# A change to a kernel

A Trainium2 kernel in raw Bass. Each change is traced through the code before it is run; then its result is given, and at the end why.

## The inputs

From the reference program:

~~~python
kernel_name = 'mk_adj_ffn_d1_adj_r2_f2d2fd'
~~~

The reference program's inputs, by name, type and shape:

~~~text
x: float32 [10000, 128]
adj: float32 [10000, 10000]
L0_gnn_item_feat: float32 [10000, 128]
L0_gnn_W_item: float32 [128, 128]
L0_gnn_b_item: float32 [128]
L0_gnn_W_user: float32 [128, 128]
L0_gnn_b_user: float32 [128]
L0_ffn_W_ih: float32 [512, 128]
L0_ffn_W_hh: float32 [512, 128]
L0_ffn_b_ih: float32 [512]
L0_ffn_b_hh: float32 [512]
L0_ffn_W_lin: float32 [2, 128]
L0_ffn_b_lin: float32 [2]
L0_ffn_fw_att: float32 [1, 128]
L0_ffn_bw_att: float32 [1, 128]
~~~

## The kernel

This version passes the check below. Parts that the changes do not touch are left out, as marked.

~~~python
from contextlib import ExitStack
import concourse.bass as bass
from concourse import mybir
P = 128
N = 10000
HID = 128
NB = 20
BW = N // NB
CH = N // P
TAIL = N - CH * P
STACK = (0, 32, 64)
STACKED = STACK[-1] + TAIL
PIECES = 20
# ... lines 14 to 16 left out
RAW = 4
CUT = 4
HALF = 2
HALVES = 2 * PIECES
LAST = PIECES - 1
assert PIECES % RAW == 0 and HALVES % CUT == 0 and SIZES[LAST] < MAXC == 2 * HALF
SUB = 4
SW = BW // SUB
HB = BW // 2
# ... lines 26 to 29 left out
K = 250
L = N // K
W = L
STEPS = W + L
KG = K // 2
HL = L // 2
PAIRS = L // 2
SLOTS = K + 1
XC = 256
ROW = XC + 2
WHOLE = BW // L
assert BW - WHOLE * L == HL
OUTS = 25
OW = N // OUTS
# ... lines 44 to 49 stand in the diff
T_BANK = (4, 5)
D_BANK = (6, 7)
# ... lines 52 to 61 stand in the diff
    f32 = mybir.dt.float32
    f32r = mybir.dt.float32r
    i32 = mybir.dt.int32
    ALU = mybir.AluOpType
    ACT = mybir.ActivationFunctionType
    ds = bass.ds
    x1_dram = nc.dram_tensor("x1_copy", (P, N), f32).ap()
    ctx = ExitStack()
    with ctx:
# ... lines 71 to 76 left out
        u = sb("u", [P, L * SLOTS])
        centre = sb("centre", [P, P])
        ident = sb("ident", [P, P])
# ... lines 80 to 85 left out
        bu = sb("bu", [P, 1])
        wx = sb("wx", [P, 4 * HID])
        wx_hi = sb("wx_hi", [P, 4 * HID], f32r)
        wx_lo = sb("wx_lo", [P, 4 * HID], f32r)
        wh = sb("wh", [P, 4 * HID])
# ... lines 91 to 103 left out
        wd = sb("wd", [P, HID])
# ... lines 105 to 113 left out
        xb = sb("xb", [P, 2, BW], f32, first)
        v = sb("v", [P, BW], f32, first)
        normed = sb("normed", [P, SUB * HID], f32, first)
# ... lines 117 to 119 left out
        rl = un_bb[:, 0:BW]
        moments = sb("moments", [SW, SUB, 6], f32, first)
# ... lines 122 to 126 left out
        rstd = sb("rstd", [SW, SUB], f32, first)
        shift_rows = sb("shift_rows", [SW, SUB], f32, first)
# ... lines 129 to 131 left out
        psG = pb("psG", [P, 2, 512], first)
        psT = pb("psT", [P, SUB * HID], first)
        psV = pb("psV", [P, 512], first)
# ... lines 135 to 137 left out
        u_hi = sb("u_hi", [P, L * ROW], f32r)
        u_lo = sb("u_lo", [P, L * ROW], f32r)
        hist = sb("hist", [P, L, K])
        C = sb("C", [P, K])
        go = sb("go", [P, 2, 2 * KG])
# ... lines 143 to 168 left out
        psZ = pb("psZ", [P, 8, 512])
# ... lines 170 to 183 left out
        halves_done = sem("halves_done")
# ... lines 185 to 187 left out
        prep = sem("prep")
# ... lines 189 to 198 left out
        ln_moments = sem("ln_moments")
# ... lines 200 to 203 left out
        ln_scale = sem("ln_scale")
        ln_normed = sem("ln_normed")
        ln_back = sem("ln_back")
        u_ready = sem("u_ready")
        x1_back = sem("x1_back")
        end_relu = sem("end_relu")
        end_x1 = sem("end_x1")
        end_rows = sem("end_rows")
        end_normed_a = sem("end_normed_a")
        end_normed_v = sem("end_normed_v")
        end_back = [sem("end_back0"), sem("end_back1")]
        end_u01 = sem("end_u01")
        end_u_a = sem("end_u_a")
        end_u_v = sem("end_u_v")
        special = sem("special")
        pads = sem("pads")
        hi2_ready = sem("hi2_ready")
        lo2_ready = sem("lo2_ready")
        z0_ready = [sem("z0_a"), sem("z0_b")]
        z1_ready = [sem("z1_a"), sem("z1_b")]
        t0_ready = [sem("t0_a"), sem("t0_b")]
        t1_ready = [sem("t1_a"), sem("t1_b")]
        parts = [sem("parts_a"), sem("parts_b")]
        c_ready = [sem("c_a"), sem("c_b")]
        th_ready = [sem("th_a"), sem("th_b")]
# ... lines 229 to 274 left out
        def steps_view():
            return u[:, :].rearrange("p (l s) -> p s l", s=SLOTS)
# ... lines 277 to 291 left out
        def zb(g, bank, par):
            return psZ[:, 2 * par + bank, :].rearrange("p (q s) -> p q s", s=XC)[:, :, g * KG:(g + 1) * KG]
# ... lines 294 to 297 left out
        def tb(g, j, n=1):
            return psZ[:, T_BANK[g], j * KG:(j + n) * KG]
        def group(t, g):
            return t[:, g * KG:(g + 1) * KG]
        block = ctx.enter_context(nc.Block())
        @block.sync
        def _(sp):
# ... lines 305 to 308 left out
            def load_block(j, wait=True, move=True, prefetch=True, items={}):
                for r in range(PIECES):
                    for h in range(2):
                        landed = raw_in[2 * (r % RAW) + h]
                        n, at = half_cols(r, h)
# ... lines 314 to 356 left out
        def _(pool):
# ... lines 358 to 375 left out
            for at in STACK:
                pool.tensor_copy(item_tail[:, at:at + TAIL], u[:, L + CH * P:L + N]).then_inc(item_tail_ready, 1)
            with nc.gpsimd.Fori(1, 2 * NB - 1) as m:
                inv_std(m)
            pool.wait_ge(u_ready, 1)
            pool.tensor_copy(by_step(0, HL, 0, 1), by_step(HL, L, 1, 2)).then_inc(special, 1)
            pool.tensor_copy(by_step(HL, L, 0, 1), by_step(0, HL, 2, 3)).then_inc(special, 1)
            inv_std(2 * NB - 1)
            pool.wait_ge(end_u_v, 1)
            pool.tensor_copy(u_head[:, :], by_step(0, L, 1, 2)).then_inc(special, 1)
            pool.memset(run[:, 0, 0, :], 0.0).then_inc(run_ready, 1)
            pool.memset(cum_head[:, 0:1], 0.0).then_inc(head_x, 1)
            pool.wait_ge(special, 3)
# ... lines 389 to 392 left out
            def move_special(a, b, s):
                for t in (u_hi, u_lo):
                    pool.tensor_copy(slot(t, a, a + HL, 1), slot(t, b, b + HL, s)).then_inc(special, 1)
# ... lines 396 to 398 left out
            pool.wait_ge(z1_ready[0], HL + 1)
            move_special(0, HL, 2)
            pool.wait_ge(z1_ready[0], 2 * HL + 1)
# ... lines 402 to 405 left out
            pool.tensor_copy(x1[:, HL:L], x1[:, 2 * L:2 * L + HL]).then_inc(head_x, 1)
            pool.wait_ge(h_ready[0], W)
            pool.wait_ge(h_ready[1], W)
            pool.tensor_copy(cap_h[:, 2:K - 1], hist[:, L - 1, 3:K]).then_inc(cap_h_ready, 1)
# ... lines 410 to 413 left out
            def write_y(i, par):
                rows = y[:, :].rearrange("p (k l) -> p l k", l=L)[:, ds(2 * i, 2), :]
                pool.tensor_tensor(rows, own[:, par, :, :], run_c[:, par, :, :], ALU.add).then_inc(y_ready, 1)
            def sums(i, par, reset=False):
# ... lines 418 to 430 left out
                rows = x1[:, :].rearrange("p (k l) -> p l k", l=L)[:, ds(2 * i, 2), :]
                pool.tensor_tensor(own[:, par, :, :], hist[:, ds(2 * i, 2), :], rows, ALU.add).then_inc(base_ready, 1)
# ... lines 433 to 442 left out
            pool.wait_ge(h_ready[0], W + HL)
            pool.tensor_copy(cap_h[:, 1:2], hist[:, HL - 1, 0:1]).then_inc(cap_h_ready, 1)
            pool.tensor_copy(cap_h[:, 0:1], hist[:, HL - 1, 2:3]).then_inc(cap_h_ready, 1)
# ... lines 446 to 462 left out
        def _(act):
            act.dma_start(wi[:, :], w_itemT).then_inc(wi_in, 16)
            act.dma_start(bi_row[:, :], b_item[0:1, :]).then_inc(bi_in, 16)
            act.dma_start(xb[:, 0, :], xT[:, cols(0)]).then_inc(x_in[0], 16)
            act.dma_start(wu[:, :], w_userT).then_inc(wu_in, 16)
            act.dma_start(bu[:, :], b_user).then_inc(wu_in, 16)
            act.wait_ge(const_ready, 7)
            nc.scalar.activation(normed[0:1, 0:1], ones[0:1, 0:1], ACT.Copy)
            def late_loads(r):
                if r == 0:
                    act.dma_start(wx[:, :], w_ihT).then_inc(wx_in, 16)
# ... lines 474 to 476 left out
                if r == 2:
                    act.dma_start(xb[:, 1, :], xT[:, cols(1)]).then_inc(x_in[1], 16)
                if r == 4:
                    act.dma_start(wh[:, :], w_hhT).then_inc(w_in, 16)
                if r == 6:
                    act.dma_start(wl[:, :], w_linT).then_inc(w_in, 16)
                if r == 7:
                    act.dma_start(bl[:, :], b_lin[0:1, :].to_broadcast([P, 2])).then_inc(w_in, 16)
# ... lines 485 to 488 left out
            def relu(j):
                act.wait_ge(halves_done, HALVES * (j + 1))
                nc.scalar.activation(rl[:, :], psG[:, j % 2, 0:BW], ACT.Relu, bias=bu[:, 0:1])\
                    .then_inc(relu_done, 1)
            def normalise(m):
                act.wait_ge(ln_scale, m + 1)
                for s in range(SUB):
                    last = nc.scalar.activation(normed[0:SW, s * HID:(s + 1) * HID], psT[0:SW, s * HID:(s + 1) * HID],
                                                ACT.Identity, bias=shift_rows[:, s:s + 1], scale=rstd[:, s:s + 1])
                last.then_inc(ln_normed, 1)
            def out_v(m):
                act.wait_ge(ln_back, m + 1)
                nc.scalar.activation(v[:, :], psV[:, 0:BW], ACT.Copy).then_inc(v_ready, 1)
            def out_u(m, odd, pair):
# ... lines 503 to 506 left out
                nc.scalar.activation(steps[:, ds(first + 2 * BW // L * pair, WHOLE), :],
                                     psV[:, a:b].rearrange("p (s l) -> p s l", l=L), ACT.Copy, bias=1.0)
                half, a = (slice(HL, L), 0) if odd else (slice(0, HL), WHOLE * L)
                nc.scalar.activation(steps[:, ds(1 + WHOLE + 2 * BW // L * pair, 1), half],
                                     psV[:, a:a + HL].unsqueeze(1), ACT.Copy, bias=1.0).then_inc(u_ready, 1)
            def split_hi(j, r, h, wait=True):
                s = 2 * r + h
                n, at = half_cols(r, h)
# ... lines 515 to 517 left out
                if wait or s >= CUT:
                    act.wait_ge(halves_done, HALVES * j + (s - CUT + 1))
                nc.scalar.activation(a_hi[:, s % CUT, 0:n], raw[:, r % RAW, at:at + n], ACT.Copy)\
# ... lines 521 to 543 left out
            def item_hi_part(q):
                act.wait_ge(item_sum, q + 1)
                n = min(4, CH + 1 - 4 * q) * HID
                src = u[:, L + 4 * q * P:L + 4 * q * P + n] if q < QUADS - 1 else sq[:, 0:n]
                nc.scalar.activation(item_hi[:, 4 * q * HID:4 * q * HID + n], src, ACT.Copy)\
                    .then_inc(item_hi_ready, 1)
            item_hi_part(0)
            body(0, wait=False, has2=False, items=True)
            with nc.scalar.Fori(0, NB // 2 - 1) as i:
# ... lines 553 to 590 stand in the diff
                if bank == 0:
                    act.wait_ge(z0_ready[g], n + 1)
                    nc.scalar.activation(tb(g, 0, 2).rearrange("p (q k) -> p q k", k=KG), zb(g, 0, par), ACT.Tanh)\
                        .then_inc(t0_ready[g], 1)
                else:
                    act.wait_ge(z1_ready[g], n + 1)
                    nc.scalar.activation(go[:, g, :].rearrange("p (q k) -> p q k", k=KG), zb(g, 1, par), ACT.Tanh)\
                        .then_inc(t1_ready[g], 1)
            def cell_tanh(n, g):
                act.wait_ge(c_ready[g], n + 1)
                nc.scalar.activation(tb(g, 3), group(C, g), ACT.Tanh, scale=0.5).then_inc(th_ready[g], 1)
            def scale_gated(i, par):
# ... lines 603 to 605 left out
                nc.scalar.activation(mgh[:, par, :, :], gh[:, par, :, :], ACT.Copy, scale=mbw[:, 0:1])\
                    .then_inc(mgh_ready, 1)
            def scale_run(i, par):
# ... lines 609 to 611 left out
                nc.scalar.activation(run_c[:, par, :, :], run[:, par, :, :], ACT.Copy, scale=dfb[:, 0:1])\
                    .then_inc(run_c_ready, 1)
            def lstm(n, par, extra=None):
                gate_pair(n, 0, 0, par)
                gate_pair(n, 0, 1, par)
                gate_pair(n, 1, 0, par)
                cell_tanh(n, 0)
                gate_pair(n, 1, 1, par)
                if extra is not None:
                    extra()
                cell_tanh(n, 1)
# ... lines 623 to 632 stand in the diff
                    lstm(4 * i + r, r % 2, lambda: input_hi(4 * i + r + 1))
            for n in range(W // 2 - 4, W // 2):
                lstm(n, n % 2, lambda: input_hi((n + 1) % PAIRS))
            with nc.scalar.Fori(W // 8, W // 4) as i:
                for r in range(4):
                    lstm(4 * i + r, r % 2)
            for r in range(3):
                lstm(W + r, r % 2)
            lstm_pair(0, 0)
# ... lines 642 to 648 left out
            nc.scalar.activation(shift[:, :], cum[:, 0:K], ACT.Identity, scale=dfb[:, 0:1], bias=total[:, 0:1])\
# ... lines 650 to 652 left out
            with act.If(redo > 0):
                act.wait_ge(out_done, 16 * OUTS)
                act.dma_start(x1, x1_dram).then_inc(g_x1, 16)
                with nc.scalar.Fori(0, N) as t:
                    act.wait_ge(g_z, t + 1)
                    nc.scalar.activation(g_gt[:, :], psZ[:, 0, 0:4], ACT.Tanh).then_inc(g_t, 1)
                    act.wait_ge(g_c, t + 1)
                    nc.scalar.activation(g_tanh[:, :], g_C[:, :], ACT.Tanh, scale=0.5).then_inc(g_th, 1)
# ... lines 661 to 665 left out
        def _(pe):
            def to_rows(m, par):
                if not (isinstance(m, int) and m == 0):
                    pe.wait_ge(ln_normed, m)
                for s in range(SUB):
                    last = pe.transpose(psT[0:SW, s * HID:(s + 1) * HID], xb[:, par, s * SW:(s + 1) * SW], ident[:, :])
                last.then_inc(ln_rows, 1)
            def to_columns(m, reader=None, count=0):
                pe.wait_ge(ln_normed, m + 1)
                if reader is not None:
                    pe.wait_ge(reader, count)
                for s in range(SUB):
                    last = pe.transpose(psV[:, s * SW:(s + 1) * SW], normed[0:SW, s * HID:(s + 1) * HID],
                                        ident[0:SW, 0:SW])
                last.then_inc(ln_back, 1)
            def body(j, par, has2=True, has1=True, items=False):
                bank = psG[:, par, 0:BW]
                for r in range(PIECES):
# ... lines 684 to 687 left out
                    for h in range(2):
                        s = 2 * r + h
                        pe.wait_ge(lo_ready, HALVES * j + s + 1)
                        for i in range(half_cols(r, h)[0] // BW):
                            c = STARTS[r] + h * HALF + i
                            if c == CH:
                                last = pe.matmul(bank, item_hi[0:STACKED, c * HID:(c + 1) * HID],
# ... lines 695 to 702 left out
                            last = pe.matmul(bank, w_lo, hi, start=False, stop=False)
                        last.then_inc(halves_done, 1)
# ... lines 705 to 729 left out
                    if has1 and r == AT["back1"]:
                        to_columns(2 * j + 1, u_ready if has2 else v_ready, j if has2 else 1)
            def item_quad(q):
# ... lines 733 to 740 left out
                for c in range(4 * q, min(4 * q + 4, CH + 1)):
                    rows = P if c < CH else STACKED
                    columns = u[:, L + c * P:L + (c + 1) * P] if c < CH else item_tail[:, :]
                    last = pe.matmul(psI[0:rows, q % 2, (c % 4) * HID:(c % 4 + 1) * HID], columns, wi[:, :],
                                     start=True, stop=True)
                last.then_inc(item_psum, 1)
# ... lines 747 to 753 left out
            with nc.tensor.Fori(0, NB // 2 - 1) as i:
                body(2 * i + 1, 1)
                body(2 * i + 2, 0)
            body(NB - 1, 1, has1=False)
            def from_input_f32(n, g, row):
                for bank in range(2):
                    for j in range(2):
                        q = 2 * bank + j
                        if n == 0 and q == 1:
                            continue
                        at = j * XC + g * KG
                        last = pe.matmul(psZ[:, 2 * n + bank, at:at + KG], wx[:, q * HID:(q + 1) * HID],
                                         u[:, row * SLOTS + g * KG:row * SLOTS + (g + 1) * KG],
# ... lines 767 to 796 stand in the diff
                    hi, lo = (t[:, ds(row * ROW + late, XC)] for t in (u_hi, u_lo))
                    z = psZ[:, 2 * par + q // 2, (q % 2) * XC:(q % 2 + 1) * XC]
                    if part == 0:
                        pe.matmul(z, w_hi, hi, start=(q % 2 == 0), stop=False, skip_group_check=True)
                    if part == 1:
                        pe.matmul(z, w_hi, lo, start=False, stop=False, skip_group_check=True)
                    if part == 2:
                        pe.matmul(z, w_lo, hi, start=False, stop=False, skip_group_check=True)
            def from_state(n, g, row, par):
                pe.wait_ge(h_ready[g], n)
                for bank in range(2):
                    if g == 1:
                        pe.wait_ge((t0_ready, t1_ready)[bank][0], n + 1)
                    for j in range(2):
                        q = 2 * bank + j
                        at = j * XC + g * KG
                        last = pe.matmul(psZ[:, 2 * par + bank, at:at + KG], wh[:, q * HID:(q + 1) * HID],
                                         hist[:, row, g * KG:(g + 1) * KG], start=False, stop=True,
                                         skip_group_check=True)
                    last.then_inc((z0_ready, z1_ready)[bank][g], 1)
            def logits(row, par, half):
                pe.matmul(psZ[:, D_BANK[par], half * K:(half + 1) * K], wd[:, :], hist[:, row, :],
                          start=True, stop=True).then_inc(d_ready, 1)
            def lstm(n, row, par, next_row, late=0, lo=None, logit=None):
                from_state(n, 0, row, par)
                if next_row is not None:
                    if lo is not None:
                        pe.wait_ge(lo2_ready, lo)
                    pe.wait_ge(t1_ready[1], n)
                    from_input(PASSES[:BETWEEN], next_row, 1 - par, late)
                from_state(n, 1, row, par)
                if logit is not None:
                    logit()
                if next_row is not None:
                    from_input(PASSES[BETWEEN:], next_row, 1 - par, late)
            def lstm_pair(i, par):
                for half in range(2):
                    n = W + 2 * i + half + 1
                    if half == 0 and not (isinstance(i, int) and i < 2):
# ... lines 836 to 853 stand in the diff
                for r in range(4):
                    lstm(4 * i + r, 4 * i + r - 1, r % 2, 4 * i + r + 1, lo=2 * i + (r + 1) // 2)
            for n in range(W - 4, W - 1):
                lstm(n, n - 1, n % 2, n + 1, lo=(n + 1) // 2)
            pe.wait_ge(special, 5)
            pe.wait_ge(lo2_ready, PAIRS)
            lstm(W - 1, W - 2, 1, 0, 1)
            lstm(W, W - 1, 0, 1, 1)
            pe.wait_ge(wd_ready, 2)
            pe.wait_ge(head_h, 1)
            pe.matmul(psZ[:, D_BANK[1], 0:L], wd[:, :], h_head[:, :], start=True, stop=True).then_inc(head_d, 1)
# ... lines 865 to 870 left out
            pe.wait_ge(special, 7)
# ... lines 872 to 877 left out
            def add_up(w, columns, at, first=False, last=False):
                return pe.matmul(psZ[:, SUM_BANK[at], 0:K], w[:, :], columns, start=first, stop=last,
                                 skip_group_check=True)
            def add_total(columns, first=False, last=False):
                return pe.matmul(psZ[:, TOT_BANK, 0:K], ident[:, :], columns, start=first, stop=last)
            pe.wait_ge(t1_ready[0], STEPS)
            pe.wait_ge(t1_ready[1], STEPS)
            pe.wait_ge(run_ready, 2 * PAIRS - 1)
            add_up(ident, hist[:, L - 2, :], 0, first=True)
# ... lines 887 to 895 left out
            add_up(ident, last_row(x1, L - 2), 0, last=True).then_inc(row_sums, 1)
            pe.wait_ge(gated, PAIRS + 1)
            add_total(gh[:, 1, 1, :], last=True).then_inc(totals, 1)
# ... lines 899 to 901 left out
            add_up(ident, last_row(x1, L - 1), 1, last=True).then_inc(row_sums, 1)
            pe.wait_ge(check, 5)
            pe.matmul(psZ[:, OK_BANK, 0:1], ones[:, :], okmin[:, :], start=True, stop=True).then_inc(ok_sum, 1)
            pe.wait_ge(flag_ready, 1)
            redo = pe.value_load(flag[0:1, 0:1], min_val=0, max_val=1)
            with pe.If(redo > 0):
                pe.wait_ge(g_restored, 2)
                with nc.tensor.Fori(0, K) as k:
                    with nc.tensor.Fori(0, L) as l:
                        pe.wait_ge(g_h, k * L + l + 1)
                        for q in range(4):
# ... lines 913 to 915 left out
                            last = pe.matmul(psZ[:, 0, q:q + 1], wh[:, q * HID:(q + 1) * HID], g_H[:, :],
                                             start=False, stop=True)
                        last.then_inc(g_z, 1)
# ... lines 919 to 924 left out
        def _(dve):
            def stats(m):
                dve.wait_ge(ln_rows, m + 1)
                for s in range(SUB):
                    dve.bn_stats(moments[:, s, :], psT[0:SW, s * HID:(s + 1) * HID]).then_inc(ln_moments, 1)
            def pair_up(m):
                dve.wait_ge(ln_moments, SUB * (m + 1))
                dve.tensor_tensor(mean_gap[:, :], moments[:, :, 1], moments[:, :, 4], ALU.subtract).then_inc(ln_pair, 1)
                dve.tensor_tensor(spread[:, :], moments[:, :, 2], moments[:, :, 5], ALU.add).then_inc(ln_pair, 1)
                dve.tensor_tensor(mean_sum[:, :], moments[:, :, 1], moments[:, :, 4], ALU.add).then_inc(ln_pair, 1)
            def eps(m):
                dve.wait_ge(ln_pair, 3 * (m + 1))
                dve.tensor_tensor(gap_sq[:, :], mean_gap[:, :], mean_gap[:, :], ALU.mult).then_inc(ln_terms, 1)
                dve.tensor_scalar(spread[:, :], spread[:, :], 1.0 / HID, EPS, ALU.mult, ALU.add).then_inc(ln_terms, 1)
                dve.wait_ge(ln_terms, 2 * (m + 1))
                dve.scalar_tensor_tensor(var[:, :], gap_sq[:, :], 0.25, spread[:, :], ALU.mult, ALU.add)\
                    .then_inc(ln_eps, 1)
            def row_scale(m):
                dve.wait_ge(ln_rstd, m + 1)
                dve.scalar_tensor_tensor(shift_rows[:, :], mean_sum[:, :], -0.5, rstd[:, :], ALU.mult, ALU.mult)\
                    .then_inc(ln_scale, 1)
            def add_relu(j):
                dve.wait_ge(relu_done, j + 1)
                dve.tensor_tensor(xb[:, j % 2, :], xb[:, j % 2, :], rl[:, :], ALU.add).then_inc(x1_ready, 1)
            def split_lo(j, r, h):
                s = 2 * r + h
                n, at = half_cols(r, h)
                dve.wait_ge(hi_ready, HALVES * j + s + 1)
                tail = s == HALVES - 1
                m = n - BW if tail else n
                last = dve.tensor_tensor(a_lo[:, s % CUT, 0:m], raw[:, r % RAW, at:at + m],
                                         a_hi[:, s % CUT, 0:m].bitcast(f32), ALU.subtract)
                if tail:
                    mid = slice(STACK[1], STACK[1] + TAIL)
                    last = dve.tensor_tensor(a_hi[mid, s % CUT, m:n], raw[mid, r % RAW, at + m:at + n],
                                             a_hi[mid, s % CUT, m:n].bitcast(f32), ALU.subtract)
                last.then_inc(lo_ready, 1)
            def item_sum_part(q):
# ... lines 963 to 971 left out
                dve.memset(sq[:, 0:n * HID], 0.0).then_inc(prep, 1)
                dve.wait_ge(prep, 1)
                for c0, c1, a, b in ((0, n - 1, 0, P), *((n - 1, n, a, a + TAIL) for a in STACK)):
                    dve.tensor_tensor(sq[a:b, c0 * HID:c1 * HID].rearrange("p (c h) -> p c h", h=HID),
                                      psI[a:b, q % 2, c0 * HID:c1 * HID].rearrange("p (c h) -> p c h", h=HID),
                                      bi[a:b, :].unsqueeze(1).to_broadcast([b - a, c1 - c0, HID]), ALU.add)\
                        .then_inc(item_sum if a == STACK[-1] else prep, 1)
                dve.wait_ge(prep, 4)
            def item_lo_part(q):
# ... lines 981 to 983 left out
                last = dve.tensor_tensor(item_lo[:, 4 * q * HID:(4 * q + n) * HID], src,
                                         item_hi[:, 4 * q * HID:(4 * q + n) * HID].bitcast(f32), ALU.subtract)
                if q == QUADS - 1:
                    low = slice(STACK[-1], STACKED)
                    own_hi = item_hi[low, CH * HID:(CH + 1) * HID]
                    last.then_inc(prep, 1)
                    dve.wait_ge(prep, 5)
                    last = dve.tensor_tensor(own_hi, sq[low, (n - 1) * HID:n * HID], own_hi.bitcast(f32), ALU.subtract)
                last.then_inc(item_ready, 1)
            def prepare(r):
                if r == PREP["wx"]:
                    dve.wait_ge(wx_psum, 1)
                    for q0, q1, by in ((0, 2, 0.5), (2, 3, 1.0), (3, 4, 0.5)):
                        dve.tensor_scalar(wx[:, q0 * HID:q1 * HID], psW[:, q0 * HID:q1 * HID], by, None, ALU.mult)\
                            .then_inc(prep, 1)
                if r == PREP["wh"]:
                    dve.wait_ge(w_in, 16 * 5)
                    for q0, q1, by in ((0, 2, 0.25), (2, 3, 0.5), (3, 4, 0.25)):
                        dve.tensor_scalar(wh[:, q0 * HID:q1 * HID], wh[:, q0 * HID:q1 * HID], by, None, ALU.mult)\
                            .then_inc(prep, 1)
                if r == PREP["small"]:
                    dve.tensor_tensor(wdc[:, :], wl[:, 1:2], wl[:, 0:1], ALU.subtract).then_inc(prep, 1)
                    dve.tensor_tensor(thr0[:, :], bl[:, 0:1], bl[:, 1:2], ALU.subtract).then_inc(prep, 1)
                    dve.tensor_scalar(hfw[:, :], fwc[:, :], 0.5, None, ALU.mult).then_inc(prep, 1)
                    dve.tensor_scalar(mbw[:, :], bwc[:, :], -0.5, None, ALU.mult).then_inc(prep, 1)
                if r == PREP["wx_hi"]:
                    dve.wait_ge(prep, 15)
                    dve.tensor_scalar(wx_hi[:, :], wx[:, :], 1.0, None, ALU.mult).then_inc(prep, 1)
                    dve.tensor_tensor(dfb[:, :], hfw[:, :], mbw[:, :], ALU.add).then_inc(dfb_ready, 1)
                if r == PREP["wx_lo"]:
                    dve.wait_ge(prep, 16)
                    dve.tensor_tensor(wx_lo[:, :], wx[:, :], wx_hi[:, :].bitcast(f32), ALU.subtract).then_inc(prep, 1)
                if r == PREP["wd"]:
                    dve.wait_ge(dfb_ready, 1)
                    dve.tensor_scalar(dfd[:, :], ident[:, :], dfb[:, 0:1], None, ALU.mult).then_inc(dfd_ready, 1)
                    dve.tensor_scalar(thr[:, :], thr0[:, :], 2.0, None, ALU.mult).then_inc(wd_ready, 1)
                    dve.tensor_scalar(wd[:, :], ones[:, :], wdc[:, 0:1], None, ALU.mult).then_inc(wd_ready, 1)
            def body(j, has2=True, has1=True, items=False):
                for r in range(PIECES):
# ... lines 1023 to 1030 left out
                    if items and r == FIRST["stats"]:
                        stats(0)
                        pair_up(0)
                        eps(0)
                    if items and r == FIRST["scale"]:
                        row_scale(0)
# ... lines 1037 to 1040 left out
                    if has2 and r == AT["pair2"]:
                        pair_up(2 * j)
                    if has2 and r == AT["eps2"]:
                        eps(2 * j)
                    if has2 and r == AT["scale2"]:
                        row_scale(2 * j)
                    if has1 and r == AT["stats1"]:
                        stats(2 * j + 1)
                    if has1 and r == AT["pair1"]:
                        pair_up(2 * j + 1)
                    if has1 and r == AT["eps1"]:
                        eps(2 * j + 1)
                    if has1 and r == AT["scale1"]:
                        row_scale(2 * j + 1)
            dve.wait_ge(bi_psum, 1)
            dve.tensor_copy(bi[:, :], psW[:, 0:HID]).then_inc(bi_ready, 1)
            dve.wait_ge(bi_ready, 1)
            item_sum_part(0)
            item_sum_part(1)
            item_lo_part(0)
            body(0, has2=False, items=True)
# ... lines 1062 to 1094 stand in the diff
                    .then_inc(parts[g], 1)
            def input_product(n, g):
                dve.wait_ge(t1_ready[g], n + 1)
                dve.scalar_tensor_tensor(ig[:, g, :], tb(g, 0), 1.0, go[:, g, 0:KG], ALU.add, ALU.mult)\
                    .then_inc(parts[g], 1)
            def cell(n, g):
                dve.wait_ge(parts[g], 2 * n)
                dve.scalar_tensor_tensor(group(C, g), tb(g, 2), 0.5, ig[:, g, :], ALU.mult, ALU.add)\
                    .then_inc(c_ready[g], 1)
            def state(n, g, row):
                dve.wait_ge(th_ready[g], n + 1)
                dve.scalar_tensor_tensor(hist[:, row, g * KG:(g + 1) * KG], go[:, g, KG:2 * KG], 1.0, tb(g, 3),
                                         ALU.add, ALU.mult).then_inc(h_ready[g], 1)
            def lstm(n, row):
                forget_product(n, 0)
                input_product(n, 0)
                cell(n, 0)
                forget_product(n, 1)
                state(n, 0, row)
                input_product(n, 1)
                cell(n, 1)
                state(n, 1, row)
            def gate(i, par):
                dve.wait_ge(d_ready, 2 * i + 2)
                if not (isinstance(i, int) and i < 2):
                    dve.wait_ge(run_ready, 2 * i - 1)
                    dve.wait_ge(mgh_ready, i - 1)
                d = psZ[:, D_BANK[par], 0:2 * K].rearrange("p (s k) -> p s k", k=K)
                dve.scalar_tensor_tensor(gh[:, par, :, :], d, thr[:, 0:1], hist[:, ds(2 * i, 2), :],
                                         ALU.is_gt, ALU.mult).then_inc(gated, 1)
            def lstm_pair(i, par):
# ... lines 1126 to 1141 stand in the diff
                    lstm(4 * i + r, 4 * i + r)
            dve.wait_ge(h_ready[0], W)
            dve.tensor_copy(h_head[:, :], hist[:, :, 1]).then_inc(head_h, 1)
            dve.wait_ge(c_ready[0], W)
            dve.wait_ge(c_ready[1], W)
            dve.tensor_copy(cap_c[:, 2:K - 1], C[:, 3:K]).then_inc(cap_ready, 1)
            dve.wait_ge(wd_ready, 2)
            lstm(W, 0)
            lstm(W + 1, 1)
            dve.wait_ge(head_d, 1)
            dve.scalar_tensor_tensor(gh_head[:, :], psZ[:, D_BANK[1], 0:L], thr[:, 0:1], h_head[:, :],
                                     ALU.is_gt, ALU.mult).then_inc(head_steps, 1)
# ... lines 1154 to 1159 left out
            dve.scalar_tensor_tensor(y_head[:, :], gh_head[:, :], mbw[:, 0:1], h_head[:, :], ALU.mult, ALU.add)\
# ... lines 1161 to 1163 left out
            dve.scalar_tensor_tensor(y_head[:, :], cum_head[:, 0:L], dfb[:, 0:1], y_head[:, :], ALU.mult, ALU.add)\
# ... lines 1165 to 1172 left out
            dve.wait_ge(c_ready[0], W + HL)
            dve.tensor_copy(cap_c[:, 1:2], C[:, 0:1]).then_inc(cap_ready, 1)
            dve.tensor_copy(cap_c[:, 0:1], C[:, 2:3]).then_inc(cap_ready, 1)
# ... lines 1176 to 1181 left out
            def gate_row(half):
                dve.scalar_tensor_tensor(gh[:, 1, half, :], psZ[:, D_BANK[1 - half], 0:K], thr[:, 0:1],
                                         hist[:, L - 2 + half, :], ALU.is_gt, ALU.mult).then_inc(gated, 1)
# ... lines 1185 to 1223 left out
            dve.wait_ge(c_ready[0], STEPS)
            dve.wait_ge(c_ready[1], STEPS)
# ... lines 1226 to 1228 left out
            dve.tensor_tensor(dif[:, 0:K - 1], hist[:, L - 1, 0:K - 1], cap_h[:, :], ALU.subtract).then_inc(check, 1)
            dve.tensor_tensor(dif[:, K - 1:], C[:, 0:K - 1], cap_c[:, :], ALU.subtract).then_inc(check, 1)
            dve.wait_ge(check, 2)
            dve.tensor_tensor(dif[:, :], dif[:, :], dif[:, :], ALU.mult).then_inc(check, 1)
# ... lines 1233 to 1240 left out
            dve.tensor_scalar(y[:, 2 * L:2 * L + HL], y[:, HL:L], shift_ps[:, 0:1], None, ALU.add).then_inc(head_out, 1)
# ... lines 1242 to 1248 left out
            dve.tensor_scalar(flag[:, :], psZ[:, OK_BANK, 0:1], float(P) - 0.5, None, ALU.is_lt).then_inc(flag_ready, 1)
            dve.wait_ge(flag_ready, 1)
            redo = dve.value_load(flag[0:1, 0:1], min_val=0, max_val=1)
            with dve.If(redo > 0):
                dve.wait_ge(out_done, 16 * OUTS)
                head_hi, head_lo = (slot(t, 0, L, 1).rearrange("p l s -> p (l s)") for t in (u_hi, u_lo))
                dve.tensor_scalar(head_hi, u_head[:, :], 1.0, None, ALU.mult).then_inc(g_restored, 1)
# ... lines 1256 to 1277 left out
                with nc.vector.Fori(0, NB) as f:
                    rows = g_hist_rows[:, ds(f * BW, BW)]
# ... lines 1280 to 1294 left out
                    dve.tensor_tensor(x1[:, ds(f * BW, BW)], rows, x1[:, ds(f * BW, BW)], ALU.add).then_inc(g_out, 1)
                dve.wait_ge(g_out, 4 * NB + 1)
# ... lines 1297 to 1299 left out
                with nc.vector.Fori(0, OUTS) as f:
                    rows = y[:, ds(f * OW, OW)]
                    dve.tensor_scalar(rows, rows, total[:, 0:1], None, ALU.add).then_inc(g_final, 1)
# ... lines 1303 to 1331 left out
~~~

## The check

Each version is built for the chip and then run in the instruction-level simulator with its race detector on. The run must end, and the outputs must be finite and agree with the reference within bounds. A version can fail by a data race, a semaphore race, a deadlock, NaN or inf, wrong values, a read of memory that it has not written, or a refusal by the build. The simulator fills memory that was never written with NaN and refuses most reads of bytes that still belong to an earlier tile.

## Change 1, to the kernel above

~~~diff
--- before.py
+++ after.py
@@ -44,6 +44,7 @@
 PASSES = [(q, part) for q in range(4) for part in range(3)]
 HI_ONLY = [(q, part) for part in (0, 2) for q in range(4)]
 LO_ONLY = [(q, 1) for q in range(4)]
+KEEP_WARM = 8
 BETWEEN = 4
 HANDOVER_TOL = 2.0 ** -19
 assert K * L == N and OW % L == 0 and L % 8 == 0 and OW >= 3 * L
@@ -52,10 +53,10 @@
 SUM_BANK, TOT_BANK = (0, 3), 1
 SHIFT_BANK, OK_BANK = 4, 2
 CHECK_AFTER = 15
+PREP = dict(wx=8, wh=10, small=11, wx_hi=12, wx_lo=13, wd=14)
 AT = dict(relu=1, x1=2, bias=2, rows2=3, stats2=4, pair2=5, eps2=5, scale2=6, norm2=7, back2=8, out2=10,
           rows1=12, stats1=13, pair1=14, eps1=14, scale1=15, norm1=16, back1=17, out1=19,
           store=7, load=11, wx=10)
-PREP = dict(wx=8, wh=10, small=11, wx_hi=12, wx_lo=13, wd=14)
 FIRST = dict(rows=0, stats=1, scale=2, norm=3, back=4, out=5, bias=7)
 def program(nc, xT, itemT, adj_main, adj_tail, w_itemT, b_item, w_userT, b_user, w_ihT, w_hhT,
             b_ih, b_hh, w_linT, b_lin, fw, bw, out):
@@ -553,38 +554,6 @@
                 body(2 * i + 1, odd=0, pair=i)
                 body(2 * i + 2, odd=1, pair=i)
             body(NB - 1, has1=False, odd=0, pair=NB // 2 - 1)
-            act.wait_ge(halves_done, HALVES * NB)
-            for h in range(2):
-                nc.scalar.activation(rl[:, h * HB:(h + 1) * HB], psG[:, 1, h * HB:(h + 1) * HB], ACT.Relu,
-                                     bias=bu[:, 0:1]).then_inc(end_relu, 1)
-            def first_gates(g):
-                act.wait_ge(z0_ready[g], 1)
-                nc.scalar.activation(tb(g, 0), psZ[:, 0, g * KG:(g + 1) * KG], ACT.Tanh).then_inc(t0_ready[g], 1)
-                act.wait_ge(z1_ready[g], 1)
-                nc.scalar.activation(go[:, g, :].rearrange("p (q k) -> p q k", k=KG), zb(g, 1, 0), ACT.Tanh)\
-                    .then_inc(t1_ready[g], 1)
-            def first_cell_tanh(g):
-                act.wait_ge(c_ready[g], 1)
-                nc.scalar.activation(tb(g, 3), group(C, g), ACT.Tanh, scale=0.5).then_inc(th_ready[g], 1)
-            first_gates(0)
-            first_cell_tanh(0)
-            act.wait_ge(ln_scale, 2 * NB)
-            for s in range(2):
-                nc.scalar.activation(normed[0:SW, s * HID:(s + 1) * HID], psT[0:SW, s * HID:(s + 1) * HID],
-                                     ACT.Identity, bias=shift_rows[:, s:s + 1], scale=rstd[:, s:s + 1])\
-                    .then_inc(end_normed_a, 1)
-            act.wait_ge(end_back[0], 1)
-            whole = psT[:, HL:HL + 6 * L].rearrange("p (s l) -> p s l", l=L)
-            slots = steps_view()
-            nc.scalar.activation(slots[:, K - 11:K - 5, 0:2], whole[:, :, 0:2], ACT.Copy, bias=1.0).then_inc(end_u01, 1)
-            nc.scalar.activation(slots[:, K - 11:K - 6, 2:L], whole[:, 0:5, 2:L], ACT.Copy, bias=1.0)
-            nc.scalar.activation(slots[:, K - 6:K - 5, 2:HB - HL - 5 * L], whole[:, 5:6, 2:HB - HL - 5 * L],
-                                 ACT.Copy, bias=1.0)
-            act.wait_ge(end_u_v, 1)
-            first_gates(1)
-            first_cell_tanh(1)
-            nc.scalar.activation(slots[:, K - 12:K - 11, HL:L], psT[:, 0:HL].unsqueeze(1), ACT.Copy, bias=1.0)\
-                .then_inc(end_u_a, 1)
             def input_hi(m):
                 nc.scalar.activation(pair_of(u_hi, m, ROW), pair_of(u, m, SLOTS), ACT.Copy).then_inc(hi2_ready, 1)
             def gate_pair(n, g, bank, par):
@@ -623,10 +592,51 @@
             def lstm_pair(i, par):
                 lstm(W + 2 * i + 3, 1, lambda: scale_gated(i, par))
                 lstm(W + 2 * i + 4, 0, lambda: scale_run(i, par))
+            act.wait_ge(halves_done, HALVES * NB)
+            for h in range(2):
+                nc.scalar.activation(rl[:, h * HB:(h + 1) * HB], psG[:, 1, h * HB:(h + 1) * HB], ACT.Relu,
+                                     bias=bu[:, 0:1]).then_inc(end_relu, 1)
+            def first_gates(g):
+                act.wait_ge(z0_ready[g], 1)
+                nc.scalar.activation(tb(g, 0), psZ[:, 0, g * KG:(g + 1) * KG], ACT.Tanh).then_inc(t0_ready[g], 1)
+                act.wait_ge(z1_ready[g], 1)
+                nc.scalar.activation(go[:, g, :].rearrange("p (q k) -> p q k", k=KG), zb(g, 1, 0), ACT.Tanh)\
+                    .then_inc(t1_ready[g], 1)
+            def first_cell_tanh(g):
+                act.wait_ge(c_ready[g], 1)
+                nc.scalar.activation(tb(g, 3), group(C, g), ACT.Tanh, scale=0.5).then_inc(th_ready[g], 1)
+            first_gates(0)
+            first_cell_tanh(0)
+            act.wait_ge(ln_scale, 2 * NB)
+            for s in range(2):
+                nc.scalar.activation(normed[0:SW, s * HID:(s + 1) * HID], psT[0:SW, s * HID:(s + 1) * HID],
+                                     ACT.Identity, bias=shift_rows[:, s:s + 1], scale=rstd[:, s:s + 1])\
+                    .then_inc(end_normed_a, 1)
+            gate_pair(1, 0, 0, 1)
+            gate_pair(1, 0, 1, 1)
+            act.wait_ge(end_back[0], 1)
+            whole = psT[:, HL:HL + 6 * L].rearrange("p (s l) -> p s l", l=L)
+            slots = steps_view()
+            nc.scalar.activation(slots[:, K - 11:K - 5, 0:2], whole[:, :, 0:2], ACT.Copy, bias=1.0).then_inc(end_u01, 1)
+            nc.scalar.activation(slots[:, K - 11:K - 6, 2:L], whole[:, 0:5, 2:L], ACT.Copy, bias=1.0)\
+                .then_inc(end_u_a, 1)
+            nc.scalar.activation(slots[:, K - 6:K - 5, 2:HB - HL - 5 * L], whole[:, 5:6, 2:HB - HL - 5 * L],
+                                 ACT.Copy, bias=1.0).then_inc(end_u_a, 1)
+            act.wait_ge(end_u_v, 1)
+            act.wait_ge(end_u_a, 2)
+            input_hi(1)
+            first_gates(1)
+            cell_tanh(1, 0)
+            first_cell_tanh(1)
+            nc.scalar.activation(slots[:, K - 12:K - 11, HL:L], psT[:, 0:HL].unsqueeze(1), ACT.Copy, bias=1.0)\
+                .then_inc(end_u_a, 1)
             act.wait_ge(special, 2)
             act.wait_ge(dfb_ready, 1)
-            input_hi(1)
-            for r in range(1, 4):
+            gate_pair(1, 1, 0, 1)
+            gate_pair(1, 1, 1, 1)
+            input_hi(2)
+            cell_tanh(1, 1)
+            for r in range(2, 4):
                 lstm(r, r % 2, lambda: input_hi(r + 1))
             with nc.scalar.Fori(1, W // 8 - 1) as i:
                 for r in range(4):
@@ -767,30 +777,6 @@
                                          start=(j == 0 and g == 0), stop=False, skip_group_check=True)
                     if n == 0:
                         last.then_inc((z0_ready, z1_ready)[bank][g], 1)
-            pe.wait_ge(prep, 17)
-            pe.wait_ge(u_ready, NB - 1)
-            pe.wait_ge(special, 2)
-            from_input_f32(0, 0, 0)
-            from_input_f32(1, 0, 1)
-            for h, rows in enumerate((psT, psV)):
-                pe.wait_ge(end_x1, h + 1)
-                if h == 0:
-                    pe.wait_ge(ln_normed, 2 * NB - 1)
-                for s in range(2):
-                    at = h * HB + s * SW
-                    last = pe.transpose(rows[0:SW, s * HID:(s + 1) * HID], xb[:, 1, at:at + SW], ident[:, :])
-                last.then_inc(end_rows, 1)
-            pe.wait_ge(end_relu, 2)
-            for s in range(2):
-                pe.wait_ge(end_normed_v, s + 1)
-                last = pe.transpose(psG[:, 1, s * SW:(s + 1) * SW], normed[0:SW, (2 + s) * HID:(3 + s) * HID],
-                                    ident[0:SW, 0:SW])
-            last.then_inc(end_back[1], 1)
-            pe.wait_ge(end_normed_a, 2)
-            for s in range(2):
-                last = pe.transpose(psT[:, s * SW:(s + 1) * SW], normed[0:SW, s * HID:(s + 1) * HID],
-                                    ident[0:SW, 0:SW])
-            last.then_inc(end_back[0], 1)
             def from_input(passes, row, par, late=0):
                 for q, part in passes:
                     w_hi, w_lo = (w[:, q * HID:(q + 1) * HID] for w in (wx_hi, wx_lo))
@@ -836,18 +822,45 @@
                         pe.wait_ge(gated, i - 1)
                     lstm(n, 2 * i + half, 1 - half, 2 * i + half + 2, 1,
                          logit=lambda: logits(2 * i + half, par, half))
+            pe.wait_ge(prep, 17)
+            pe.wait_ge(u_ready, NB - 1)
+            pe.wait_ge(special, 2)
+            from_input_f32(0, 0, 0)
+            from_input_f32(1, 0, 1)
+            for h, rows in enumerate((psT, psV)):
+                pe.wait_ge(end_x1, h + 1)
+                if h == 0:
+                    pe.wait_ge(ln_normed, 2 * NB - 1)
+                for s in range(2):
+                    at = h * HB + s * SW
+                    last = pe.transpose(rows[0:SW, s * HID:(s + 1) * HID], xb[:, 1, at:at + SW], ident[:, :])
+                last.then_inc(end_rows, 1)
+            pe.wait_ge(end_relu, 2)
+            for _ in range(KEEP_WARM):
+                pe.matmul(psG[:, 1, 0:P], ident[:, :], ident[:, :], start=True, stop=True)
+            from_state(1, 0, 0, 1)
+            for s in range(2):
+                pe.wait_ge(end_normed_v, s + 1)
+                last = pe.transpose(psG[:, 1, s * SW:(s + 1) * SW], normed[0:SW, (2 + s) * HID:(3 + s) * HID],
+                                    ident[0:SW, 0:SW])
+            last.then_inc(end_back[1], 1)
+            pe.wait_ge(end_normed_a, 2)
+            for s in range(2):
+                last = pe.transpose(psT[:, s * SW:(s + 1) * SW], normed[0:SW, s * HID:(s + 1) * HID],
+                                    ident[0:SW, 0:SW])
+            last.then_inc(end_back[0], 1)
             pe.wait_ge(end_u01, 2)
             pe.wait_ge(t1_ready[0], 1)
             from_input_f32(0, 1, 0)
+            pe.wait_ge(t1_ready[0], 2)
             from_input_f32(1, 1, 1)
-            from_state(1, 0, 0, 1)
-            from_state(1, 1, 0, 1)
             pe.wait_ge(pads, 2)
             pe.wait_ge(t1_ready[1], 1)
             pe.wait_ge(hi2_ready, 1)
             from_input(HI_ONLY, 2, 0)
             pe.wait_ge(lo2_ready, 1)
             from_input(LO_ONLY, 2, 0)
+            from_state(1, 1, 0, 1)
             for n in range(2, 4):
                 lstm(n, n - 1, n % 2, n + 1, lo=(n + 1) // 2)
             with nc.tensor.Fori(1, W // 4 - 1) as i:
@@ -1062,33 +1075,6 @@
             with nc.vector.Fori(1, NB - 1) as j:
                 body(j)
             body(NB - 1, has1=False)
-            for h in range(2):
-                dve.wait_ge(end_relu, h + 1)
-                dve.tensor_tensor(xb[:, 1, h * HB:(h + 1) * HB], xb[:, 1, h * HB:(h + 1) * HB],
-                                  rl[:, h * HB:(h + 1) * HB], ALU.add).then_inc(end_x1, 1)
-            for h, rows in enumerate((psT, psV)):
-                dve.wait_ge(end_rows, h + 1)
-                for s in range(2):
-                    dve.bn_stats(moments[:, 2 * h + s, :], rows[0:SW, s * HID:(s + 1) * HID]).then_inc(ln_moments, 1)
-            pair_up(2 * NB - 1)
-            eps(2 * NB - 1)
-            def first_cell(g):
-                dve.wait_ge(t1_ready[g], 1)
-                dve.scalar_tensor_tensor(group(C, g), tb(g, 0), 1.0, go[:, g, 0:KG], ALU.add, ALU.mult)\
-                    .then_inc(c_ready[g], 1)
-            first_cell(0)
-            dve.wait_ge(halves_done, HALVES * NB)
-            for t in (u_hi, u_lo):
-                pad = t[:, :].rearrange("p (l s) -> p l s", s=ROW)[:, :, SLOTS:ROW]
-                dve.tensor_scalar(pad, ident[:, 0:1].unsqueeze(1).to_broadcast([P, L, ROW - SLOTS]), 0.0, None,
-                                  ALU.mult).then_inc(pads, 1)
-            row_scale(2 * NB - 1)
-            dve.wait_ge(ln_scale, 2 * NB)
-            for s in range(2, SUB):
-                dve.tensor_scalar(normed[0:SW, s * HID:(s + 1) * HID], psV[0:SW, (s - 2) * HID:(s - 1) * HID],
-                                  rstd[:, s:s + 1], shift_rows[:, s:s + 1], ALU.mult, ALU.add)\
-                    .then_inc(end_normed_v, 1)
-            slots = steps_view()
             def forget_product(n, g):
                 dve.wait_ge(t0_ready[g], n + 1)
                 dve.scalar_tensor_tensor(tb(g, 2), tb(g, 1), 1.0, group(C, g), ALU.add, ALU.mult)\
@@ -1126,16 +1112,51 @@
                 lstm(W + 2 * i + 2, 2 * i + 2)
                 gate(i, par)
                 lstm(W + 2 * i + 3, 2 * i + 3)
+            for h in range(2):
+                dve.wait_ge(end_relu, h + 1)
+                dve.tensor_tensor(xb[:, 1, h * HB:(h + 1) * HB], xb[:, 1, h * HB:(h + 1) * HB],
+                                  rl[:, h * HB:(h + 1) * HB], ALU.add).then_inc(end_x1, 1)
+            for h, rows in enumerate((psT, psV)):
+                dve.wait_ge(end_rows, h + 1)
+                for s in range(2):
+                    dve.bn_stats(moments[:, 2 * h + s, :], rows[0:SW, s * HID:(s + 1) * HID]).then_inc(ln_moments, 1)
+            pair_up(2 * NB - 1)
+            eps(2 * NB - 1)
+            def first_cell(g):
+                dve.wait_ge(t1_ready[g], 1)
+                dve.scalar_tensor_tensor(group(C, g), tb(g, 0), 1.0, go[:, g, 0:KG], ALU.add, ALU.mult)\
+                    .then_inc(c_ready[g], 1)
+            first_cell(0)
+            dve.wait_ge(halves_done, HALVES * NB)
+            for t in (u_hi, u_lo):
+                pad = t[:, :].rearrange("p (l s) -> p l s", s=ROW)[:, :, SLOTS:ROW]
+                dve.tensor_scalar(pad, ident[:, 0:1].unsqueeze(1).to_broadcast([P, L, ROW - SLOTS]), 0.0, None,
+                                  ALU.mult).then_inc(pads, 1)
             state(0, 0, 0)
+            row_scale(2 * NB - 1)
+            dve.wait_ge(ln_scale, 2 * NB)
+            for s in range(2, SUB):
+                dve.tensor_scalar(normed[0:SW, s * HID:(s + 1) * HID], psV[0:SW, (s - 2) * HID:(s - 1) * HID],
+                                  rstd[:, s:s + 1], shift_rows[:, s:s + 1], ALU.mult, ALU.add)\
+                    .then_inc(end_normed_v, 1)
+            slots = steps_view()
             dve.wait_ge(end_back[1], 1)
             whole = psG[:, 1, HB - 6 * L:HB].rearrange("p (s l) -> p s l", l=L)
             dve.tensor_scalar(slots[:, K - 5:K + 1, 0:2], whole[:, :, 0:2], 1.0, None, ALU.add).then_inc(end_u01, 1)
             dve.tensor_scalar(slots[:, K - 5:K + 1, 2:L], whole[:, :, 2:L], 1.0, None, ALU.add)
             dve.tensor_scalar(slots[:, K - 6:K - 5, L - (HB - 6 * L):L], psG[:, 1, 0:HB - 6 * L].unsqueeze(1), 1.0,
                               None, ALU.add).then_inc(end_u_v, 1)
+            forget_product(1, 0)
+            input_product(1, 0)
+            cell(1, 0)
             first_cell(1)
+            state(1, 0, 1)
             state(0, 1, 0)
-            for r in range(1, 4):
+            forget_product(1, 1)
+            input_product(1, 1)
+            cell(1, 1)
+            state(1, 1, 1)
+            for r in range(2, 4):
                 lstm(r, r)
             with nc.vector.Fori(1, W // 4) as i:
                 for r in range(4):
~~~

### Trace

1. The diff, in order.
- Constants: `KEEP_WARM = 8` is added and `PREP` moves above `AT` with the same values.
- ACT: the end phase moves below the helper definitions. `gate_pair(1, 0, *, 1)` is placed before the `end_back[0]` wait, and `end_u_a` now gets three increments. `input_hi(1)` moves before `first_gates(1)`, and step 1 of the recurrence is written out.
- PE: the end phase moves below the definitions. Eight warm-up matmuls write `psG[:, 1, 0:P]`. `from_state(1, 0, 0, 1)` moves ahead of the last transposes, a wait `t1_ready[0] >= 2` is added, and `from_state(1, 1, 0, 1)` moves after `from_input` of row 2.
- DVE: the same move. `state(0, 0, 0)` goes before `row_scale`, and step 1 is interleaved around `first_cell(1)`.

2. Names. ACT calls `gate_pair`, `cell_tanh` and `input_hi`, PE calls `from_state`, and DVE calls `forget_product`, `input_product`, `cell` and `state`. All are now defined above the calls. `PREP` is used only inside functions.

3. Warm-up matmuls: can they destroy something live in `psG` half 1? The relu reads it. PE has passed `pe.wait_ge(end_relu, 2)`, so both halves are read. DVE later reads columns 0 to 249. The two transposes with SW = 125 write all of those after the warm-up, and matmuls complete in program order. `ident` is an f32 SBUF tile of 128 by 128, so a 128-column output fits the bank. No other engine touches this half between `end_relu` 2 and `end_back[1]`. It is clean provided tb(1) is not used yet; step 6 covers that.

4. Can `from_state(1, 0, 0, 1)` close a cycle? It waits for `h_ready[0] >= 1`, from DVE `state(0, 0, 0)`, which needs `th_ready[0] >= 1`. That comes from `first_cell_tanh(0)`, which needs `c_ready[0] >= 1` from `first_cell(0)`. The latter needs `t1_ready[0] >= 1`, which rests on `from_input_f32(0, 0, 0)`, earlier on PE. On DVE, `first_cell(0)` follows the bn_stats, which need `end_rows`, also earlier on PE. `row_scale` now follows `state(0, 0, 0)`, and nothing before that state needs `ln_scale`: ACT waits for it only after `first_cell_tanh(0)`. No cycle so far.

5. Accumulation in banks 2 and 3. `from_input_f32(1, 0, 1)` starts each bank at j = 0, g = 0, clearing the bank's bits. `from_state(1, 0)` adds to columns 0:125 and 256:381. `from_input_f32(1, 1, 1)` comes later with start False on columns 125:250 and 381:506, whose bits are clear, so it overwrites as the Trainium skill's PSUM page describes. `from_state(1, 1)` then adds. Each column receives input plus state once.
Does PE write banks 2 and 3 while ACT reads them? The added `pe.wait_ge(t1_ready[0], 2)` is met by `gate_pair(1, 0, 1, 1)`, ACT's second read. `t1_ready[0]` is 1 after `first_gates(0)` and 2 there. Collision is excluded.

6. Gate buffers at n = 1, group 0. ACT writes tb(0,0:2) in bank 4 and go[:,0]. The earlier readers are `first_cell(0)` and `state(0,0,0)`. ACT waits for `z0_ready[0] >= 2`, which PE gives only after `h_ready[0] >= 1`, so both readers are done. DVE's next bank 4 access waits for `t0_ready[0] >= 2`.
Then `cell(1, 0)` waits `parts[0] >= 2`, exactly its two products. `cell_tanh(1, 0)` waits `c_ready[0] >= 2`, and `state(1, 0, 1)` waits `th_ready[0] >= 2`.
For bank 5, `first_gates(1)` follows `act.wait_ge(end_u_v, 1)`, by which DVE's reads of `psG` half 1 are complete, even if that half shares this bank.

7. ACT against DVE in the middle. ACT: `input_hi(1)`, `first_gates(1)`, `cell_tanh(1,0)`, `first_cell_tanh(1)`. DVE: `cell(1,0)`, `first_cell(1)`, `state(1,0,1)`, `state(0,1,0)`. `cell(1,0)` needs only ACT's earlier gate pair. `first_cell(1)` needs `t1_ready[1] >= 1`, given before ACT blocks. Each wait points to earlier work.
`first_gates(1)` needs `from_input_f32(0,1,0)`, whose `end_u01 >= 2` takes one increment each from ACT and DVE, both already issued.

8. Does `input_hi(1)` read u too early? It covers rows 2 and 3. Slot 0 there comes from the pool's `special` copies, and `act.wait_ge(special, 2)` now stands after the read. However, ACT has passed `z0_ready[0] >= 1`, signalled by PE after `pe.wait_ge(special, 2)`, so the order holds through PE.
DVE's slots are covered by `end_u_v`. ACT's own slots K-11 to K-6 are covered by `act.wait_ge(end_u_a, 2)`, with one increment per copy. Slot K-12 is written later, but only rows HL:L = 20:40, outside rows 2 and 3. Row 20 is first read at `input_hi(10)`, after several cross-engine waits.

9. `end_u_a` now reaches 3. Any other wait on it is not in the printed lines. If the pool waits for 1, its low-part work would presumably still need `hi2_ready`, but those lines are left out and cannot be traced. All increments come from one in-order engine.

10. Row 2 and `from_state(1, 1)`. `from_input(HI_ONLY, 2, 0)` overwrites banks 0 and 1 after `t1_ready[1] >= 1`, the last read of step 0. It needs `hi2_ready >= 1`, given before `first_gates(1)`, and then `lo2_ready >= 1`, whose producer is unprinted.
`from_state(1, 1)` next needs `h_ready[1] >= 1` from `state(0,1,0)`, which depends on nothing later on PE. It also takes t0 and t1 of group 0 at 2.
ACT's `gate_pair(1, 1, *)` follows with z counts 2. go[:,1] and tb(1) are free because `state(0,1,0)` preceded `h_ready[1]`.

11. Hand-off to the loops. For n = 2, PE needs `h_ready[0] >= 2`, from `state(1,0,1)`, and `t1_ready[1] >= 2`, from `gate_pair(1,1,1,1)`. For n = 3 it needs `lo >= 2`, and `input_hi(2)` is issued before `cell_tanh(1,1)`. ACT's r = 2, 3 then issue `input_hi(3)` and `input_hi(4)`, so none is lost or doubled. Every count agrees with n on entering the loop.

12. Overlaid SBUF. `hist` row 0 is written earlier, while `normed`, `rstd` and `shift_rows` are still to be written or read. Before the change, DVE's `state(0,0,0)` ran unordered with ACT's reads of `rstd` and `shift_rows` and PE's reads of `normed`, so the layout must already have kept them apart. `ig` is also written earlier and its address is unprinted; that stays a small open risk.

13. Weighing: no printed line gives a cycle, collision or stale operand. The riskiest new access is `from_input_f32(1, 1, 1)` into banks 2 and 3 beside ACT's gate reads; `pe.wait_ge(t1_ready[0], 2)` closes it. What remains is the unprinted waits on `end_u_a` and the overlay of `ig`. The forecast is that the version should pass.

Verdict before the run: it passes the check (chance of passing: 82 in 100).

### Result

The version passed the check.

## Why change 1 passed

A near version failed with a data race:

~~~text
RaceCondition: Single-core race (core 0)
READ(u) without proper synchronization with prior op WRITE(u) which is Activation instruction #1079, but this READ is only synchronized with Activation instructions through #1075.
Prior Instruction I-1884 : ACT Activation out=[dt.float32@u_set+741:[[10040, 128], [1, 5], [251, 38]]] in=[dt.float32@psT_set+22:[[512, 128], [40, 5], [1, 38]], 1, 1, 0] func=ActivationFunctionType.Copy 
Current Instruction I-1887 : ACT Activation wait:S[end_u_v]>=1 out=[dt.float32r@u_hi_set+516:[[10320, 128], [258, 2], [1, 251]]] in=[dt.float32@u_set+502:[[10040, 128], [1, 502]], 0, 1, 0] func=ActivationFunctionType.Copy  update:S[hi2_ready]++1
~~~

From that version to this one:

~~~diff
--- before.py
+++ after.py
@@ -619,8 +619,10 @@
             slots = steps_view()
             nc.scalar.activation(slots[:, K - 11:K - 5, 0:2], whole[:, :, 0:2], ACT.Copy, bias=1.0).then_inc(end_u01, 1)
-            nc.scalar.activation(slots[:, K - 11:K - 6, 2:L], whole[:, 0:5, 2:L], ACT.Copy, bias=1.0)
+            nc.scalar.activation(slots[:, K - 11:K - 6, 2:L], whole[:, 0:5, 2:L], ACT.Copy, bias=1.0)\
+                .then_inc(end_u_a, 1)
             nc.scalar.activation(slots[:, K - 6:K - 5, 2:HB - HL - 5 * L], whole[:, 5:6, 2:HB - HL - 5 * L],
-                                 ACT.Copy, bias=1.0)
+                                 ACT.Copy, bias=1.0).then_inc(end_u_a, 1)
             act.wait_ge(end_u_v, 1)
+            act.wait_ge(end_u_a, 2)
             input_hi(1)
             first_gates(1)
~~~

The riskiest place is `input_hi(1)` on ACT. It now runs directly behind the ACT copies that write slots K-11 to K-6 of `u`, and its read takes in rows 2 and 3 of them: the message shows the read starting at `u_set+502` and running 502 elements, rows 2 and 3 whole.

The copy into `slots[:, K - 11:K - 6, 2:L]` starts at `u_set+741`, which is 2·251 + 239: row 2, slot 239, inside that range. Both instructions are on ACT, but issue order is not completion.

In the near version neither bulk copy incremented anything, and only `act.wait_ge(end_u_v, 1)`, a DVE signal, stood before the read. The race detector reported that the read was synchronised only through an earlier ACT instruction.

Here both copies carry `.then_inc(end_u_a, 1)` and `act.wait_ge(end_u_a, 2)` stands before `input_hi(1)`. The third increment comes later on the same queue, so 2 is reached by exactly these two copies.

The rule comes from the message; the Trainium skill measures the like hazard for same-engine read-after-write on VectorE, and for a ScalarE accumulator output used as the next op's `scale` operand. On PSUM, `pe.wait_ge(t1_ready[0], 2)` keeps `from_input_f32(1, 1, 1)` off banks that ACT still reads.

On a chip. No chip run of this version is shown, and a pass in the simulator leaves that open.

The trace in hindsight. The forecast was right. Step 8 decided it: it tied the `input_hi(1)` read to `act.wait_ge(end_u_a, 2)`, "with one increment per copy", which is the very line the near version lacks. Step 5 closed the PSUM hand-off with `t1_ready[0]` at 2; recounted, `first_gates(0)` gives 1 and `gate_pair(1, 0, 1, 1)` gives 2.

Step 8's phrase "ACT's own slots K-11 to K-6 are covered" holds for rows 2 and 3, which are the rows it speaks of; rows 0 and 1 go under `end_u01`. Step 13 misplaced the weight: it called `from_input_f32(1, 1, 1)` the riskiest new access, while the near version failed at `input_hi(1)`.

Steps 9 and 12 rested on left-out lines: other waits on `end_u_a`, and the address of `ig`. The pass settles both for the checker.

To carry over. When a read is moved up behind writes of the same buffer on the same ScalarE queue, check that an explicit drain stands between them or that the read waits for a semaphore count that is reached only when the last of those writes has completed; a wait on another engine's signal covers them only if that signal follows a wait, direct or through others, that shows them complete.
